# A change to a kernel

A Trainium2 kernel in raw Bass. Each change is traced through the code before it is run; then its result is given, and at the end why.

## The inputs

The reference program's inputs, by name, type and shape:

~~~text
x: float32 [2, 1024, 256]
cond_1024: float32 [2, 256]
L0_cond_weight: float32 [1, 256, 256, 1]
L0_ffn_weight: float32 [256, 256]
L0_ffn_aux_weight1: float32 [256, 256]
L0_ffn_aux_weight2: float32 [256, 256]
L0_ffn_bias: float32 [256]
L1_cond_Wq1: float32 [256, 256]
L1_cond_bq1: float32 [256]
L1_cond_Wq2: float32 [256, 256]
L1_cond_bq2: float32 [256]
L1_cond_Wk1: float32 [256, 256]
L1_cond_bk1: float32 [256]
L1_cond_Wk2: float32 [256, 256]
L1_cond_bk2: float32 [256]
L1_cond_Wv: float32 [512, 256]
L1_cond_bv: float32 [256]
L1_cond_alpha: float32 []
L1_ffn_clip_x: float32 [1]
L1_ffn_clip_down: float32 [1]
L1_ffn_w_gate: float32 [704, 256]
L1_ffn_w_up: float32 [704, 256]
L1_ffn_w_down: float32 [256, 704]
~~~

## The kernel

This version passes the check below. Parts that the changes do not touch are left out, as marked.

~~~python
import math
from contextlib import ExitStack
import concourse.bass as bass
from concourse import mybir
P = 128
B, L, D, I = 2, 1024, 256, 704
DC = D // P
NQ = L // D
TOK = B * L
NT = TOK // P
TPB = L // P
HALF = 512
NH = TOK // HALF
NG = NH
IF = I // P
IREST = I - IF * P
IC = IF + 1
QMAX = 127.0
MAGIC = 1.5 * 2.0 ** 23
MIX_SCALE = 1.0 / math.sqrt(D)
ATT_SCALE = 1.0 / math.sqrt(D)
F32 = mybir.dt.float32
F32R = mybir.dt.float32r
BF16 = mybir.dt.bfloat16
ALU = mybir.AluOpType
ACT = mybir.ActivationFunctionType
X_AXIS = mybir.AxisListType.X
R_MAX = bass.bass_isa.ReduceOp.max
assert 2 * IREST == P and DC == 2 and B == 2
def misc_schedule():
    extra = {}
# ... lines 32 to 34 left out
    extra[1].append(("rank", 0))
    for j, v in ((3, 12), (4, 13), (7, 14), (8, 15)):
        extra[j] = [("value", v)]
    extra[11], extra[12], extra[13], extra[14] = [("gate", 0)], [("gate", 1)], [("up", 0)], [("up", 1)]
    extra[NT + 2] = [("down", 0), ("down", 1)]
    order = []
    for j in range(NT + 3):
        if j >= 3:
            order.append(("out", j - 3))
        order += extra.get(j, [])
    return extra, order
def build_block(nc, x, cond, mix_w, l0_w, l0_a1, l0_a2, l0_bias, wq1, bq1, wq2, bq2, wk1, bk1, wk2, bk2,
                wv, bv, alpha, clip_x, clip_down, w_gate, w_up, w_down, out):
    extra, misc_order = misc_schedule()
    misc_at = {item: n for n, item in enumerate(misc_order)}
    def misc_reads(item):
        return sum(i[0] not in ("query", "value", "rank") for i in misc_order[:misc_at[item] + 1])
    units = [(i, tp * L) for tp in range(B) for i in range(IF)] + [(IF, 0)]
    NU = len(units)
    POOL_UNITS = range(1, NU - 2, 2)
    NPU = len(POOL_UNITS)
    def sums(u):
        return 3 if u == 0 else 2 * (u + 1)
    pieces = []
# ... lines 59 to 65 left out
    def upto(piece, stage, engine):
        return sum(q[stage] == engine for q in pieces[:pieces.index(piece) + 1])
    with ExitStack() as ctx:
        def sb(name, shape, dt, scope=ctx):
            return scope.enter_context(nc.sbuf_tensor(name, shape, dt))
        def sem(name):
            return ctx.enter_context(nc.semaphore(name))
        ident = sb("ident", [P, P], F32)
        identb = sb("identb", [P, P], BF16)
        ones = sb("ones", [P, P], F32)
# ... lines 76 to 81 left out
        VW = D + 2
# ... lines 83 to 89 left out
        on_s = sb("on_s", [P, 2, D], F32)
# ... lines 91 to 102 left out
        pth = sb("pth", [P, 2, TPB, P], F32R)
# ... lines 104 to 141 left out
                ptl = sb("ptl", [P, 2, TPB, P], F32R, inner)
# ... lines 143 to 148 left out
            sil = sb("sil", [P, 2, L], F32, scope)
            upc = sb("upc", [P, 2, L], F32, scope)
            yst = sb("yst", [P, NH, DC, HALF], F32, scope)
        ps = ctx.enter_context(nc.psum_tensor("ps", [P, 8, HALF], F32))
        MISC = 7
        EARLY_V = 12
        cs = {}
        at = 0
        for name, n in (("ss", 4), ("s2", 4), ("rt", 4), ("r0", 4), ("t0", 4), ("dn", 4), ("ucol", 2), ("wbcol", 2),
# ... lines 158 to 165 left out
        def col(name, i=0, n=1):
            a = cs[name][0] + i
            return small[:, a:a + n]
        def flat(t):
            return t.rearrange("p a b -> p (a b)")
        ld_rows, ld_scal, ld_y, ld_mix = sem("ld_rows"), sem("ld_scal"), sem("ld_y"), sem("ld_mix")
# ... lines 172 to 195 left out
        misc_ps, misc_used = sem("misc_ps"), sem("misc_used")
        s_ps, nb_ready, p_ready = sem("s_ps"), sem("nb_ready"), sem("p_ready")
        t_ps, pth_ready, ptl_ready = sem("t_ps"), sem("pth_ready"), sem("ptl_ready")
        o_ps, o_ready = sem("o_ps"), sem("o_ready")
# ... lines 200 to 204 left out
        gate_ps, up_ps, sil_ready, upc_ready = sem("gate_ps"), sem("up_ps"), sem("sil_ready"), sem("upc_ready")
        hid_dve, hid_pool = sem("hid_dve"), sem("hid_pool")
# ... lines 207 to 213 left out
        def square(w):
            return w.rearrange("(c p) n -> p c n", p=P)
        def x_rows(b, c):
            return x[b].rearrange("(c p q) f -> c p (q f)", p=P, q=NQ)[c]
        def half(n):
            return slice((n % 2) * HALF, (n % 2 + 1) * HALF)
        def hidden(u, s=slice(0, L)):
            i, t = units[u]
            return hid[:, i, t + s.start:t + s.stop] if i < IF else hidr[:, s]
        def piece_of(full, short, piece):
            n, i = piece[:2]
            s = slice(n * HALF, (n + 1) * HALF)
            return full[:, i, s] if i < IF else short[:, s]
        block = ctx.enter_context(nc.Block())
        @block.sync
        def _(sp):
            sp.dma_start(wl[:], mix_w.rearrange("a (c p) n z -> p (a c) (n z)", p=P)).then_inc(ld_mix, 16)
            sp.dma_start(xn[:, 0, 0, :], x_rows(0, 0)).then_inc(ld_x[0][0], 16)
            sp.dma_start(a1[:], square(l0_a1)).then_inc(ld_a1, 16)
            sp.dma_start(a2[:], square(l0_a2)).then_inc(ld_a2, 16)
            sp.dma_start(xn[:, 1, 0, :], x_rows(1, 0)).then_inc(ld_x[1][0], 16)
            sp.dma_start(wq2s[:], square(wq2)).then_inc(ld_qk, 16)
            sp.dma_start(wq1s[:], square(wq1)).then_inc(ld_q1, 16)
            sp.dma_start(wvf[:], wv.rearrange("(c p) n -> p c n", p=P)).then_inc(ld_v, 16)
            sp.wait_ge(g_ps, 1)
            sp.wait_ge(vec_ps, 1)
            for w, wn in ((w_gate, wgn), (w_up, wun)):
                sp.dma_start(wn[:, 0:IF, :], w[0:IF * P, :].rearrange("(c p) n -> p c n", p=P)).then_inc(ld_ffn, 16)
                for side in range(2):
                    sp.dma_start(wn[side * IREST:(side + 1) * IREST, IF, :], w[IF * P:I, :]).then_inc(ld_ffn, 16)
            sp.dma_start(wdn[:], w_down.rearrange("(c p) n -> p c n", p=P)).then_inc(ld_ffn, 16)
            for n in range(NH):
                b, q0 = n // 2, 2 * (n % 2)
                for oc in range(DC):
                    if n * DC + oc + 1 < NH * DC:
                        sp.wait_ge(y_ready, n * DC + oc + 1)
                    else:
                        sp.wait_ge(last_y_ready, 1)
                    sp.dma_start(out[b].rearrange("(c p q) f -> c p (q f)", p=P, q=NQ)[oc][:, q0 * D:(q0 + 2) * D],
                                 yst[:, n, oc, :]).then_inc(stored, 16)
            sp.wait_ge(stored, 16 * NH * DC)
        @block.scalar
        def _(act):
# ... lines 257 to 264 left out
            def copy(dst, src, ready):
                act.activation(dst, src, ACT.Copy).then_inc(ready, 1)
# ... lines 267 to 273 left out
            def x_hi(b):
                for c in range(DC):
                    act.wait_ge(ld_x[b][c], 16)
                    copy(xh[:, b, c, :], xn[:, b, c, :], xh_ready)
            def mixT_hi(b):
                act.wait_ge(wT_ps, b + 1)
                copy(wTh[:, b], ps[:, 4 + b, :], wTh_ready)
            def mixed_hi(n):
                for c in range(DC):
                    act.wait_ge(ct_ps, n * DC + c + 1)
                    copy(cth[:, n % 2, c, :], ps[:, c, :], cth_ready)
# ... lines 285 to 324 left out
            layer0_out(3)
            def query_hi(g, c, src):
                act.activation(xh[:, g // 2, c, half(g)], src, ACT.Identity, bias=col("ucol", c)).then_inc(qh_ready, 1)
            for c in range(DC):
                act.wait_ge(q0_ps, c + 1)
                query_hi(0, c, ps[:, c, :])
            def value_hi(v, bank):
                copy(vh[:, v, :], ps[:, bank, 0:D], vh_ready)
            def softmax(j):
                act.wait_ge(nb_ready, j + 1)
                if j >= 2:
                    act.wait_ge(t_ps, 2 * (j - 1))
                if j >= 4:
                    act.wait_ge(o_ready, j - 3)
                act.activation(prob[:, j % 2, :], ps[:, 2 * (j % 2):2 * (j % 2) + 2, :], ACT.Exp,
                               bias=col("nb", j % 2), scale=ATT_SCALE,
                               accum_out=col("ls", j % 4)).then_inc(p_ready, 1)
            def probT_hi(j):
                for a in range(2):
                    act.wait_ge(t_ps, 2 * j + a + 1)
                    if j >= 2:
                        act.wait_ge(o_ps, j - 1)
                    copy(pth[:, j % 2, a * 4:(a + 1) * 4, :], ps[:, 4 + a, :], pth_ready)
            def out_hi(j):
                act.wait_ge(misc_ps, misc_at[("out", j)] + 1)
                act.wait_ge(rcol_ready, DC)
                for c in range(DC):
                    ins = act.activation(outT[:, c, j * P:(j + 1) * P], ps[:, MISC, c * P:(c + 1) * P], ACT.Identity,
                                         bias=col("rcol", c * B + j // TPB))
                ins.then_inc(misc_used, 1)
            def extra_read(item):
                act.wait_ge(misc_ps, misc_at[item] + 1)
                if item[0] == "query":
                    query_hi(item[1], item[2], ps[:, MISC, :])
                elif item[0] == "value":
                    value_hi(item[1], MISC)
                else:
                    src = ps[:, MISC, :].bitcast(BF16)
                    kind, c = item
                    if kind == "down":
                        act.activation(downT[:, :, c * P:(c + 1) * P],
                                       src[:, 0:IC * P].rearrange("p (i n) -> p i n", i=IC),
                                       ACT.Copy).then_inc(misc_used, 1)
                    else:
                        act.activation((gateT if kind == "gate" else upT)[:, c, :], src[:, 0:I],
                                       ACT.Copy).then_inc(misc_used, 1)
            for v in range(EARLY_V):
                if v in (4, 8):
                    softmax(v // 4 - 1)
                act.wait_ge(v_ps, v + 1)
                value_hi(v, 4 + (v + 2) % 4)
            for j in range(1, NT + 3):
                if j >= 2 and j - 2 < NT:
                    probT_hi(j - 2)
                if j >= 3:
                    out_hi(j - 3)
                if 2 <= j < NT:
                    softmax(j)
                for item in extra.get(j, []):
                    if item[0] != "rank":
                        extra_read(item)
                if j == NT:
                    act.activation(col("junk"), ones[:, 0:1], ACT.Silu)
            def round_off(dst, src, clipped, count, ready):
                act.wait_ge(clipped, count)
                act.activation(dst, src, ACT.Identity, bias=-MAGIC).then_inc(ready, 1)
            def x_round(n):
                for c in range(DC):
                    s = slice(n * HALF, (n + 1) * HALF)
                    round_off(xq[:, c, s], outT[:, c, s], xclip_ready, n * DC + c + 1, xq_ready)
            x_round(0)
            x_round(1)
            act.wait_ge(scales_ready, 1)
            def silu(u, s):
                act.activation(sil[:, u % 2, s], flat(ps[:, 4 * (u % 2):4 * (u % 2) + 2, :])[:, s], ACT.Silu,
                               scale=gus[:, units[u][0]:units[u][0] + 1]).then_inc(sil_ready, 1)
            for u, (i, _) in enumerate(units[:-1]):
                act.wait_ge(gate_ps, sums(u))
                if u >= 2:
                    act.wait_ge(hid_dve if u % 2 == 0 else hid_pool, u // 2)
                silu(u, slice(0, L))
                if u in POOL_UNITS:
                    act.wait_ge(up_ps, sums(u))
                    act.activation(upc[:, (u // 2) % 2, :], flat(ps[:, 6:8, :]), ACT.Copy,
                                   scale=gus[:, IC + i:IC + i + 1]).then_inc(upc_ready, 1)
                if u in (1, 3):
                    x_round(2 + u // 2)
            act.wait_ge(hid_dve, NU // 2)
            for a in range(2):
                act.wait_ge(gate_ps, 2 * NU - 1 + a)
                silu(NU - 1, slice(a * HALF, (a + 1) * HALF))
            def rows_out(n, ocs=range(DC)):
                for oc in ocs:
                    act.wait_ge(y_ps, n * DC + oc + 1)
                    copy(yst[:, n, oc, :], ps[:, 4 + 2 * (n % 2) + oc, :], y_ready)
# ... lines 420 to 435 left out
        def _(dve):
            steps = [0]
            def link(ins):
                steps[0] += 1
                ins.then_inc(dve_step, 1)
                dve.wait_ge(dve_step, steps[0])
            def low(dst, src, hi, ready):
                dve.tensor_tensor(dst, src, hi.bitcast(F32), ALU.subtract).then_inc(ready, 1)
            dve.memset(ones[:], 1.0).then_inc(ones_ready, 1)
# ... lines 445 to 476 left out
            def mixed_lo(n):
                for c in range(DC):
                    dve.wait_ge(cth_ready, n * DC + c + 1)
                    low(ctl[:, n % 2, c, :], ps[:, c, :], cth[:, n % 2, c, :], ctl_ready)
# ... lines 481 to 526 left out
            layer0_add(3)
            def query_lo(g, c, src):
                dve.wait_ge(qh_ready, g * DC + c + 1)
                dve.scalar_tensor_tensor(out=xl[:, g // 2, c, half(g)], in0=src, scalar=col("ucol", c),
                                         in1=xh[:, g // 2, c, half(g)].bitcast(F32), op0=ALU.add,
                                         op1=ALU.subtract).then_inc(ql_ready, 1)
            for c in range(DC):
                query_lo(0, c, ps[:, c, :])
            def value_lo(v, bank):
                dve.wait_ge(vh_ready, v + 1)
                dve.tensor_scalar(tcol[:, v:v + 1], ps[:, bank, D:D + 1], col("bb0"), None, ALU.add)
                low(vl[:, v, :], ps[:, bank, 0:D], vh[:, v, :], vl_ready)
            def row_max(j):
                dve.wait_ge(s_ps, j + 1)
                if j >= 2:
                    dve.wait_ge(p_ready, j - 1)
                link(dve.tensor_reduce(col("mx", j % 2), flat(ps[:, 2 * (j % 2):2 * (j % 2) + 2, :]), X_AXIS, ALU.max))
                link(dve.tensor_tensor(col("m2", j % 2), col("mx", j % 2), tcol[:, j:j + 1], ALU.add))
                dve.tensor_scalar(col("nb", j % 2), col("m2", j % 2), tcol[:, j:j + 1], -ATT_SCALE, ALU.subtract,
                                  ALU.mult).then_inc(nb_ready, 1)
            def probT_lo(j):
                for a in range(2):
                    dve.wait_ge(pth_ready, 2 * j + a + 1)
                    low(flat(ptl[:, j % 2, a * 4:(a + 1) * 4, :]), ps[:, 4 + a, :],
                        flat(pth[:, j % 2, a * 4:(a + 1) * 4, :]), ptl_ready)
            def attention_out(j):
                dve.wait_ge(p_ready, j + 1)
                link(dve.reciprocal(col("rl", j % 2), col("ls", j % 4)))
                dve.wait_ge(o_ps, j + 1)
                if j >= 2:
                    dve.wait_ge(misc_ps, misc_at[("out", j - 2)] + 1)
                dve.tensor_scalar(on_s[:, j % 2, :], ps[:, 6, (j % 2) * D:(j % 2 + 1) * D], col("rl", j % 2), None,
                                  ALU.mult).then_inc(o_ready, 1)
            def out_max(j):
                dve.wait_ge(misc_used, misc_reads(("out", j)))
                dve.tensor_reduce(amax[:, j:j + 1], outT[:, :, j * P:(j + 1) * P], mybir.AxisListType.XY, ALU.max,
                                  apply_absolute_value=True).then_inc(am_ready, 1)
            def ffn_weight_scales(k):
                dve.wait_ge(ld_ffn, 16 * 7)
                s, wn = ((slice(0, IC), wgn), (slice(IC, 2 * IC), wun), (slice(2 * IC, 2 * IC + DC), wdn))[k]
                link(dve.tensor_reduce(wmax[:, s], wn[:], X_AXIS, ALU.max, apply_absolute_value=True))
                link(dve.tensor_scalar(wsc[:, s], wmax[:, s], 1.0 / QMAX, None, ALU.mult))
                dve.reciprocal(winv[:, s], wsc[:, s]).then_inc(winv_ready, 1)
            def rank_one():
                dve.wait_ge(ea_ready, B)
                link(dve.tensor_scalar(col("se", 0, 2), col("ea", 0, 2), float(L), None, ALU.mult))
                link(dve.reciprocal(col("re", 0, 2), col("se", 0, 2)))
                link(dve.tensor_tensor(col("re", 0, 2), col("re", 0, 2), col("ea", 0, 2), ALU.mult))
                dve.wait_ge(ld_scal, 48)
                link(dve.tensor_scalar(col("nap", 0, 2), col("re", 0, 2), scal[:, 0:1], -1.0, ALU.mult, ALU.mult))
                link(dve.tensor_scalar(col("coef", 0, 2), col("nap", 0, 2), float(L), 1.0, ALU.mult, ALU.add))
                xs = col("xs", 0, 8).rearrange("p (b h c) -> p b h c", b=B, h=2)
                link(dve.tensor_tensor(col("xsum", 0, 4).rearrange("p (b c) -> p b c", b=B), xs[:, :, 0, :],
                                       xs[:, :, 1, :], ALU.add))
                for b in range(B):
                    into = [col(v, 0, 4).rearrange("p (c b) -> p c b", b=B)[:, :, b] for v in ("vx", "vc")]
                    dve.tensor_scalar(into[0], col("xsum", b * DC, DC), col("nap", b), None,
                                      ALU.mult).then_inc(vxc_ready, 1)
                    dve.tensor_scalar(into[1], cols[:, C_COND + b * DC:C_COND + (b + 1) * DC], col("coef", b), None,
                                      ALU.mult).then_inc(vxc_ready, 1)
                dve.wait_ge(sige_ready, 1)
                link(dve.tensor_scalar(col("sg", 0, 2), col("ew", 0, 2), 1.0, None, ALU.add))
                link(dve.reciprocal(col("sg", 0, 2), col("sg", 0, 2)))
                link(dve.tensor_scalar(col("sg127", 0, 2), col("sg", 0, 2), 1.0 / QMAX, None, ALU.mult))
# ... lines 591 to 593 left out
                    dve.wait_ge(vl_ready, v + 1)
                    row_max(v // 4)
            rank_one()
            for j in range(1, NT + 3):
                items = [i for i in extra.get(j, []) if i[0] in ("query", "value", "rank")]
                def extra_lo(item):
                    dve.wait_ge(misc_ps, misc_at[item] + 1)
                    if item[0] == "query":
                        query_lo(item[1], item[2], ps[:, MISC, :])
                    elif item[0] == "value":
                        value_lo(item[1], MISC)
                    else:
                        for c in range(DC):
                            dve.scalar_tensor_tensor(out=col("rcol", c * B, B), in0=col("coef", 0, 2),
                                                     scalar=cols[:, C_BV + c:C_BV + c + 1],
                                                     in1=ps[:, MISC, 2 * c:2 * c + 2],
                                                     op0=ALU.mult, op1=ALU.add).then_inc(rcol_ready, 1)
                if j in (2, EARLY_V):
                    dve.wait_ge(vl_ready, EARLY_V if j == 2 else NT)
                if j >= 2 and j - 2 < NT:
                    probT_lo(j - 2)
                if 2 <= j < NT:
                    row_max(j)
                if j >= 3:
                    out_max(j - 3)
                if j >= 2 and j - 2 < NT:
                    attention_out(j - 2)
                for item in items:
                    extra_lo(item)
                if j in (4, 5, 6):
                    ffn_weight_scales(j - 4)
            dve.wait_ge(am_ready, NT)
            dve.tensor_reduce(col("am"), amax[:], X_AXIS, ALU.max).then_inc(am_ready, 1)
            dve.wait_ge(ama_ready, 1)
            link(dve.tensor_scalar(col("sx"), col("ama"), col("sg127", 0), None, ALU.mult))
            link(dve.reciprocal(col("ix"), col("sx")))
            def quantise(t, inv, ready):
                link(dve.tensor_scalar(t, t, inv, MAGIC, ALU.mult, ALU.add))
                dve.tensor_scalar(t, t, MAGIC + QMAX, MAGIC - QMAX - 1.0, ALU.min, ALU.max).then_inc(ready, 1)
            def x_quantise(n):
                for c in range(DC):
                    quantise(outT[:, c, n * HALF:(n + 1) * HALF], col("ix"), xclip_ready)
            x_quantise(0)
            dve.tensor_scalar(gus[:], wsc[:, 0:12], col("sx"), None, ALU.mult).then_inc(scales_ready, 1)
            x_quantise(1)
            dve.wait_ge(scales_ready, 1)
            def multiply(u, s=slice(0, L)):
                i, k = units[u][0], u % 2
                dve.scalar_tensor_tensor(out=hidden(u, s), in0=flat(ps[:, 4 * k + 2:4 * k + 4, :])[:, s],
                                         scalar=gus[:, IC + i:IC + i + 1], in1=sil[:, k, s], op0=ALU.mult,
                                         op1=ALU.mult).then_inc(hid_dve, 1)
            def hidden_max(u, s=slice(0, L), at_col=None):
                at_col = u if at_col is None else at_col
                dve.tensor_reduce(hmax[:, at_col:at_col + 1], hidden(u, s), X_AXIS, ALU.max,
                                  apply_absolute_value=True).then_inc(hm_ready, 1)
            for u in range(0, NU - 1, 2):
                dve.wait_ge(sil_ready, u + 1)
                dve.wait_ge(up_ps, sums(u))
                multiply(u)
                if u >= 2:
                    dve.wait_ge(hid_pool, u // 2)
                    hidden_max(u - 1)
                dve.wait_ge(hid_dve, u // 2 + 1)
                hidden_max(u)
                if u in (0, 2):
                    x_quantise(2 + u // 2)
            dve.wait_ge(sil_ready, NU - 1)
            dve.wait_ge(up_ps, 2 * (NU - 1))
            multiply(NU - 2)
            dve.wait_ge(hid_dve, NU // 2 + 1)
            hidden_max(NU - 2)
            for a in range(2):
                s = slice(a * HALF, (a + 1) * HALF)
                dve.wait_ge(sil_ready, NU + a)
                dve.wait_ge(up_ps, 2 * NU - 1 + a)
                multiply(NU - 1, s)
                dve.wait_ge(hid_dve, NU // 2 + 2 + a)
                hidden_max(NU - 1, s, NU - 1 + a)
            dve.wait_ge(hm_ready, NU + 1)
            dve.tensor_reduce(col("hm"), hmax[:], X_AXIS, ALU.max).then_inc(hm_ready, 1)
            dve.wait_ge(hma_ready, 1)
# ... lines 675 to 677 left out
            def down_out(n):
                for c in range(DC):
                    dve.wait_ge(yT_ps, n * DC + c + 1)
                    t = x1T[:, n, c, :]
                    dve.scalar_tensor_tensor(out=t, in0=ps[:, 2 * (n % 2) + c, :], scalar=col("dsc", c), in1=t,
                                             op0=ALU.mult, op1=ALU.add).then_inc(yT_ready, 1)
# ... lines 684 to 703 left out
        def _(pool):
# ... lines 705 to 717 left out
            def link(ins):
                steps[0] += 1
                ins.then_inc(pool_step, 1)
                pool.wait_ge(pool_step, steps[0])
            def x1_lo(n):
                for c in range(DC):
                    pool.wait_ge(x1h_ready, n * DC + c + 1)
                    pool.tensor_tensor(x1l[:, n // 2, c, half(n)], x1T[:, n, c, :],
                                       x1h[:, n // 2, c, half(n)].bitcast(F32), ALU.subtract).then_inc(x1l_ready, 1)
# ... lines 727 to 732 left out
            for k, wn in enumerate((wgn, wun, wdn)):
# ... lines 734 to 736 left out
                for i in range(IC if k < 2 else DC):
# ... lines 738 to 742 left out
                    pool.tensor_scalar(w8[k][:, i * width:(i + 1) * width], w, -MAGIC, 1.0, ALU.add,
                                       ALU.mult).then_inc(w8_ready, 1)
            pool.wait_ge(am_ready, NT + 1)
            pool.partition_all_reduce(col("ama"), col("am"), P, R_MAX).then_inc(ama_ready, 1)
            pool.wait_ge(ama_ready, 1)
            for u in POOL_UNITS:
                pool.wait_ge(sil_ready, u + 1)
                pool.wait_ge(upc_ready, u // 2 + 1)
                pool.tensor_tensor(hidden(u), upc[:, (u // 2) % 2, :], sil[:, 1, :], ALU.mult).then_inc(hid_pool, 1)
            pool.wait_ge(hid_pool, NPU)
            pool.wait_ge(hm_ready, NU + 2)
            pool.partition_all_reduce(col("hma"), col("hm"), P, R_MAX).then_inc(hma_ready, 1)
            pool.wait_ge(ih_ready, 1)
# ... lines 756 to 767 left out
        def _(pe):
            def square_T(bank, w):
                for i in range(DC):
                    for o in range(DC):
                        last = pe.transpose(ps[:, bank, i * D + o * P:i * D + (o + 1) * P], w[:, o, i * P:(i + 1) * P],
                                            ident[:])
                return last
            def square_mm(bank, aT, b):
                for m in range(DC):
                    for k in range(DC):
                        last = pe.matmul(ps[:, bank, m * D:(m + 1) * D], aT[:, k, m * P:(m + 1) * P], b[:, k, :],
                                         start=(k == 0), stop=(k == DC - 1))
                return last
            def three_passes(dst, operands, before=None):
                passes = [p for ah, al, bh, bl in operands for p in ((ah, bh), (ah, bl), (al, bh))]
                for n, (a, b) in enumerate(passes):
                    if before:
                        before(n)
                    last = pe.matmul(dst, a, b, start=(n == 0), stop=(n == len(passes) - 1))
                return last
# ... lines 788 to 879 left out
            def query(g, c, bank):
                b = g // 2
                pe.wait_ge(x1l_ready, DC * (g + 1))
                return three_passes(ps[:, bank, :], [(gh[:, k, c * P:(c + 1) * P], gl[:, k, c * P:(c + 1) * P],
                                                      x1h[:, b, k, half(g)], x1l[:, b, k, half(g)])
                                                     for k in range(DC)])
# ... lines 886 to 889 left out
            def value(v, bank):
                b, t = v // TPB, slice((v % TPB) * P, (v % TPB + 1) * P)
                if v % 4 == 0:
                    pe.wait_ge(x1l_ready, DC * (v // 4 + 1))
                return three_passes(ps[:, bank, 0:VW], [(x1h[:, b, k, t], x1l[:, b, k, t], wvh[:, k, :], wvl[:, k, :])
                                                        for k in range(DC)])
            def scores(j):
                b, t = j // TPB, slice((j % TPB) * P, (j % TPB + 1) * P)
                pe.wait_ge(ql_ready, DC * (j // 4 + 1))
                if j == 0:
                    pe.wait_ge(x1l_ready, DC * 2)
                if j < 2:
                    pe.wait_ge(tanh_ready, DC * NH)
                else:
                    pe.wait_ge(p_ready, j - 1)
                for a in range(2):
                    s = slice(a * HALF, (a + 1) * HALF)
                    last = three_passes(ps[:, 2 * (j % 2) + a, :],
                                        [(xh[:, b, k, t], xl[:, b, k, t], x1h[:, b, k, s], x1l[:, b, k, s])
                                         for k in range(DC)])
                last.then_inc(s_ps, 1)
            def prob_T(j):
                pe.wait_ge(p_ready, j + 1)
                for a in range(2):
                    if j == 0:
                        pe.wait_ge(vl_ready, EARLY_V)
                    else:
                        pe.wait_ge(ptl_ready, 2 * j + a - 1)
                    for k in range(4):
                        last = pe.transpose(ps[:, 4 + a, k * P:(k + 1) * P],
                                            prob[:, j % 2, (4 * a + k) * P:(4 * a + k + 1) * P], ident[:])
                    last.then_inc(t_ps, 1)
            def attend(j):
                b = j // TPB
                if j >= 2:
                    pe.wait_ge(o_ready, j - 1)
                if j % TPB == 0:
                    pe.wait_ge(vl_ready, max(TPB * (b + 1), EARLY_V))
                pe.wait_ge(ptl_ready, 2 * j + 1)
                def before(n):
                    if n == 12:
                        pe.wait_ge(ptl_ready, 2 * j + 2)
                three_passes(ps[:, 6, (j % 2) * D:(j % 2 + 1) * D],
                             [(pth[:, j % 2, k, :], ptl[:, j % 2, k, :], vh[:, b * TPB + k, :], vl[:, b * TPB + k, :])
                              for k in range(TPB)], before).then_inc(o_ps, 1)
            def misc_turn(item):
                if misc_at[item] == 0:
                    pe.wait_ge(vl_ready, EARLY_V)
                    return
                kind, *at_ = misc_order[misc_at[item] - 1]
                if kind == "query":
                    pe.wait_ge(ql_ready, DC * at_[0] + at_[1] + 1)
                elif kind == "value":
                    pe.wait_ge(vl_ready, at_[0] + 1)
                elif kind == "rank":
                    pe.wait_ge(rcol_ready, DC)
                else:
                    pe.wait_ge(misc_used, misc_reads((kind, *at_)))
            def out_T(j):
                misc_turn(("out", j))
                pe.wait_ge(o_ready, j + 1)
                for c in range(DC):
                    last = pe.transpose(ps[:, MISC, c * P:(c + 1) * P], on_s[:, j % 2, c * P:(c + 1) * P], ident[:])
                last.then_inc(misc_ps, 1)
            def ffn_weight_T(kind, c):
                k = {"gate": 0, "up": 1, "down": 2}[kind]
                pe.wait_ge(w8_ready, {"gate": IC, "up": 2 * IC, "down": 2 * IC + DC}[kind])
                dst = ps[:, MISC, :].bitcast(BF16)
                for i in range(IC):
                    if k < 2:
                        m = P if i < IF else IREST
                        last = pe.transpose(dst[:, i * P:i * P + m], w8[k][0:m, i * D + c * P:i * D + (c + 1) * P],
                                            identb[0:m, 0:m])
                    elif i < IF:
                        last = pe.transpose(dst[:, i * P:(i + 1) * P], w8[k][:, c * I + i * P:c * I + (i + 1) * P],
                                            identb[:])
                    else:
                        pe.transpose(dst[:, i * P:(i + 1) * P], w8[k][:, (c + 1) * I - P:(c + 1) * I], identb[:])
                        last = pe.transpose(dst[0:IREST, i * P:(i + 1) * P], w8[k][:, (c + 1) * I - IREST:(c + 1) * I],
                                            identb[:])
                return last
            def do_extra(item):
                misc_turn(item)
                if item[0] == "query":
                    last = query(item[1], item[2], MISC)
                elif item[0] == "value":
                    last = value(item[1], MISC)
                elif item[0] == "rank":
                    last = rank_columns()
                else:
                    last = ffn_weight_T(*item)
                last.then_inc(misc_ps, 1)
            for v in range(EARLY_V):
# ... lines 983 to 985 left out
                if v == 2:
                    pe.wait_ge(x1T_ready, DC * NH)
                if v in (4, 8):
                    scores(v // 4 - 1)
# ... lines 990 to 992 left out
            def rank_columns():
                pe.wait_ge(vxc_ready, 2 * B)
                for m in range(DC):
                    for k in range(DC):
                        for n, (w, v) in enumerate(((wvf[:, DC + k, :], "vx"), (wvf[:, k, :], "vc"))):
                            last = pe.matmul(ps[:, MISC, 2 * m:2 * m + 2], w[:, m * P:(m + 1) * P], col(v, k * B, B),
                                             start=(k == 0 and n == 0), stop=(k == DC - 1 and n == 1))
                return last
            for j in range(1, NT + 3):
                if 2 <= j < NT:
                    scores(j)
                if j >= 3:
                    out_T(j - 3)
                items = extra.get(j, [])
                if j >= 2 and j - 2 < NT:
                    attend(j - 2)
                for item in items[:1]:
                    do_extra(item)
                if j - 1 < NT:
                    prob_T(j - 1)
                for item in items[1:]:
                    do_extra(item)
            def ffn_half(u, g, a):
                i, t0 = units[u]
                k = u % 2
                for side in range(1 if i < IF else 2):
                    lo, m = (0, P) if i < IF else (side * IREST, IREST)
                    t = t0 + side * L + a * HALF
                    pe.wait_ge(xq_ready, DC * (t // HALF + 1))
                    for c in range(DC):
                        last = pe.matmul(ps[lo:lo + m, 4 * k + 2 * g + a, :], (gateT, upT)[g][:, c, i * P:i * P + m],
                                         xq[:, c, t:t + HALF], start=(c == 0), stop=(c == DC - 1))
                return last.then_inc(up_ps if g else gate_ps, 1)
            for a in range(2):
                for u in range(2):
                    for g in range(2):
                        if u == 1 and g == 1 and a == 0:
                            pe.wait_ge(misc_used, misc_reads(misc_order[-1]))
                        ffn_half(u, g, a)
            for u in range(2, NU - 1):
                pe.wait_ge(sil_ready, u - 1)
                for a in range(2):
                    ffn_half(u, 0, a)
                pe.wait_ge(hid_dve if u % 2 == 0 else upc_ready, u // 2)
                for a in range(2):
                    ffn_half(u, 1, a)
            pe.wait_ge(sil_ready, NU - 2)
            pe.wait_ge(hid_dve, NU // 2)
            for a in range(2):
                for g in range(2):
                    ffn_half(NU - 1, g, a)
            def down(n):
                b = n // 2
                if n == 0:
                    pe.wait_ge(hid_dve, NU // 2 + 3)
                def product(i, c):
                    dst = ps[:, 2 * (n % 2) + c, :]
                    if i < IF:
                        return pe.matmul(dst, downT[:, i, c * P:(c + 1) * P], hq[:, i, n * HALF:(n + 1) * HALF],
                                         start=(i == 0), stop=False)
                    side = slice(b * IREST, (b + 1) * IREST)
                    return pe.matmul(dst, downT[side, IF, c * P:(c + 1) * P], hqr[side, half(n)], start=False,
                                     stop=True).then_inc(yT_ps, 1)
                def piece_ready(i):
                    q = [q for q in pieces if q[:2] == (n, i)]
                    if q:
                        pe.wait_ge(hq_ready[q[0][3]], upto(q[0], 3, q[0][3]))
                if n == 0:
                    for i in range(IC):
                        piece_ready(i)
                        for c in range(DC):
                            product(i, c)
                else:
                    for c in range(DC):
                        if n >= 2:
                            pe.wait_ge(yT_ready, (n - 2) * DC + c + 1)
                        for i in range(IC):
                            if c == 0:
                                piece_ready(i)
                            product(i, c)
# ... lines 1073 to 1088 left out
INPUTS = ["x", "cond_1024", "L0_cond_weight", "L0_ffn_weight", "L0_ffn_aux_weight1", "L0_ffn_aux_weight2",
# ... lines 1090 to 1092 left out
def kernel(**inputs):
# ... lines 1094 to 1098 left out
    for name in INPUTS:
# ... lines 1100 to 1103 left out
        args.append(nc.dram_tensor(f"in_{name}", a.shape, mybir.dt.from_np(a.dtype), kind="ExternalInput").ap())
    args.append(nc.dram_tensor("result", (B, L, D), F32, kind="ExternalOutput").ap())
# ... lines 1106 to 1109 left out
~~~

## The check

Each version is built for the chip and then run in the instruction-level simulator with its race detector on. The run must end, and the outputs must be finite and agree with the reference within bounds. A version can fail by a data race, a semaphore race, a deadlock, NaN or inf, wrong values, a read of memory that it has not written, or a refusal by the build. The simulator fills memory that was never written with NaN and refuses most reads of bytes that still belong to an earlier tile.

## Change 1, to the kernel above

~~~diff
--- before.py
+++ after.py
@@ -35,13 +35,13 @@
     extra[1].append(("rank", 0))
     for j, v in ((3, 12), (4, 13), (7, 14), (8, 15)):
         extra[j] = [("value", v)]
-    extra[11], extra[12], extra[13], extra[14] = [("gate", 0)], [("gate", 1)], [("up", 0)], [("up", 1)]
-    extra[NT + 2] = [("down", 0), ("down", 1)]
+    extra[11], extra[12], extra[13] = [("gate", 0)], [("gate", 1)], [("up", 0)]
     order = []
-    for j in range(NT + 3):
+    for j in range(NT):
         if j >= 3:
             order.append(("out", j - 3))
         order += extra.get(j, [])
+    order += [("out", NT - 3), ("out", NT - 2), ("down", 0), ("out", NT - 1), ("down", 1), ("up", 1)]
     return extra, order
 def build_block(nc, x, cond, mix_w, l0_w, l0_a1, l0_a2, l0_bias, wq1, bq1, wq2, bq2, wk1, bk1, wk2, bk2,
                 wv, bv, alpha, clip_x, clip_down, w_gate, w_up, w_down, out):
@@ -51,8 +51,9 @@
         return sum(i[0] not in ("query", "value", "rank") for i in misc_order[:misc_at[item] + 1])
     units = [(i, tp * L) for tp in range(B) for i in range(IF)] + [(IF, 0)]
     NU = len(units)
-    POOL_UNITS = range(1, NU - 2, 2)
-    NPU = len(POOL_UNITS)
+    POOL_UNITS = [1, 3, 5, 7]
+    def units_upto(u, on_pool):
+        return sum((v in POOL_UNITS) == on_pool for v in range(u + 1))
     def sums(u):
         return 3 if u == 0 else 2 * (u + 1)
     pieces = []
@@ -151,6 +152,9 @@
             yst = sb("yst", [P, NH, DC, HALF], F32, scope)
         ps = ctx.enter_context(nc.psum_tensor("ps", [P, 8, HALF], F32))
         MISC = 7
+        own_bank = {("down", 0): 4, ("down", 1): 5, ("up", 1): 6}
+        def probT_bank(j, a):
+            return a + (4 if j < NT - 1 else 0)
         EARLY_V = 12
         cs = {}
         at = 0
@@ -224,6 +228,9 @@
             n, i = piece[:2]
             s = slice(n * HALF, (n + 1) * HALF)
             return full[:, i, s] if i < IF else short[:, s]
+        def multiplied(u):
+            pool_has_it = u in POOL_UNITS
+            return hid_pool if pool_has_it else hid_dve, units_upto(u, pool_has_it)
         block = ctx.enter_context(nc.Block())
         @block.sync
         def _(sp):
@@ -344,7 +351,7 @@
                     act.wait_ge(t_ps, 2 * j + a + 1)
                     if j >= 2:
                         act.wait_ge(o_ps, j - 1)
-                    copy(pth[:, j % 2, a * 4:(a + 1) * 4, :], ps[:, 4 + a, :], pth_ready)
+                    copy(pth[:, j % 2, a * 4:(a + 1) * 4, :], ps[:, probT_bank(j, a), :], pth_ready)
             def out_hi(j):
                 act.wait_ge(misc_ps, misc_at[("out", j)] + 1)
                 act.wait_ge(rcol_ready, DC)
@@ -359,7 +366,7 @@
                 elif item[0] == "value":
                     value_hi(item[1], MISC)
                 else:
-                    src = ps[:, MISC, :].bitcast(BF16)
+                    src = ps[:, own_bank.get(item, MISC), :].bitcast(BF16)
                     kind, c = item
                     if kind == "down":
                         act.activation(downT[:, :, c * P:(c + 1) * P],
@@ -373,18 +380,25 @@
                     softmax(v // 4 - 1)
                 act.wait_ge(v_ps, v + 1)
                 value_hi(v, 4 + (v + 2) % 4)
-            for j in range(1, NT + 3):
-                if j >= 2 and j - 2 < NT:
+            for j in range(1, NT):
+                if j >= 2:
                     probT_hi(j - 2)
                 if j >= 3:
                     out_hi(j - 3)
-                if 2 <= j < NT:
+                if j >= 2:
                     softmax(j)
                 for item in extra.get(j, []):
                     if item[0] != "rank":
                         extra_read(item)
-                if j == NT:
-                    act.activation(col("junk"), ones[:, 0:1], ACT.Silu)
+            probT_hi(NT - 2)
+            probT_hi(NT - 1)
+            out_hi(NT - 3)
+            act.activation(col("junk"), ones[:, 0:1], ACT.Silu)
+            for item in misc_order[misc_at[("out", NT - 2)]:]:
+                if item[0] == "out":
+                    out_hi(item[1])
+                else:
+                    extra_read(item)
             def round_off(dst, src, clipped, count, ready):
                 act.wait_ge(clipped, count)
                 act.activation(dst, src, ACT.Identity, bias=-MAGIC).then_inc(ready, 1)
@@ -392,8 +406,8 @@
                 for c in range(DC):
                     s = slice(n * HALF, (n + 1) * HALF)
                     round_off(xq[:, c, s], outT[:, c, s], xclip_ready, n * DC + c + 1, xq_ready)
-            x_round(0)
-            x_round(1)
+            for n in range(NH):
+                x_round(n)
             act.wait_ge(scales_ready, 1)
             def silu(u, s):
                 act.activation(sil[:, u % 2, s], flat(ps[:, 4 * (u % 2):4 * (u % 2) + 2, :])[:, s], ACT.Silu,
@@ -401,15 +415,16 @@
             for u, (i, _) in enumerate(units[:-1]):
                 act.wait_ge(gate_ps, sums(u))
                 if u >= 2:
-                    act.wait_ge(hid_dve if u % 2 == 0 else hid_pool, u // 2)
+                    act.wait_ge(*multiplied(u - 2))
                 silu(u, slice(0, L))
                 if u in POOL_UNITS:
+                    m = units_upto(u, True) - 1
                     act.wait_ge(up_ps, sums(u))
-                    act.activation(upc[:, (u // 2) % 2, :], flat(ps[:, 6:8, :]), ACT.Copy,
+                    if m >= 2:
+                        act.wait_ge(hid_pool, m - 1)
+                    act.activation(upc[:, m % 2, :], flat(ps[:, 4 * (u % 2) + 2:4 * (u % 2) + 4, :]), ACT.Copy,
                                    scale=gus[:, IC + i:IC + i + 1]).then_inc(upc_ready, 1)
-                if u in (1, 3):
-                    x_round(2 + u // 2)
-            act.wait_ge(hid_dve, NU // 2)
+            act.wait_ge(*multiplied(NU - 3))
             for a in range(2):
                 act.wait_ge(gate_ps, 2 * NU - 1 + a)
                 silu(NU - 1, slice(a * HALF, (a + 1) * HALF))
@@ -547,7 +562,7 @@
             def probT_lo(j):
                 for a in range(2):
                     dve.wait_ge(pth_ready, 2 * j + a + 1)
-                    low(flat(ptl[:, j % 2, a * 4:(a + 1) * 4, :]), ps[:, 4 + a, :],
+                    low(flat(ptl[:, j % 2, a * 4:(a + 1) * 4, :]), ps[:, probT_bank(j, a), :],
                         flat(pth[:, j % 2, a * 4:(a + 1) * 4, :]), ptl_ready)
             def attention_out(j):
                 dve.wait_ge(p_ready, j + 1)
@@ -594,7 +609,7 @@
                     dve.wait_ge(vl_ready, v + 1)
                     row_max(v // 4)
             rank_one()
-            for j in range(1, NT + 3):
+            for j in range(1, NT):
                 items = [i for i in extra.get(j, []) if i[0] in ("query", "value", "rank")]
                 def extra_lo(item):
                     dve.wait_ge(misc_ps, misc_at[item] + 1)
@@ -610,18 +625,24 @@
                                                      op0=ALU.mult, op1=ALU.add).then_inc(rcol_ready, 1)
                 if j in (2, EARLY_V):
                     dve.wait_ge(vl_ready, EARLY_V if j == 2 else NT)
-                if j >= 2 and j - 2 < NT:
+                if j >= 2:
                     probT_lo(j - 2)
-                if 2 <= j < NT:
                     row_max(j)
                 if j >= 3:
                     out_max(j - 3)
-                if j >= 2 and j - 2 < NT:
+                if j >= 2:
                     attention_out(j - 2)
                 for item in items:
                     extra_lo(item)
                 if j in (4, 5, 6):
                     ffn_weight_scales(j - 4)
+            probT_lo(NT - 2)
+            probT_lo(NT - 1)
+            out_max(NT - 3)
+            attention_out(NT - 2)
+            attention_out(NT - 1)
+            out_max(NT - 2)
+            out_max(NT - 1)
             dve.wait_ge(am_ready, NT)
             dve.tensor_reduce(col("am"), amax[:], X_AXIS, ALU.max).then_inc(am_ready, 1)
             dve.wait_ge(ama_ready, 1)
@@ -635,7 +656,8 @@
                     quantise(outT[:, c, n * HALF:(n + 1) * HALF], col("ix"), xclip_ready)
             x_quantise(0)
             dve.tensor_scalar(gus[:], wsc[:, 0:12], col("sx"), None, ALU.mult).then_inc(scales_ready, 1)
-            x_quantise(1)
+            for n in range(1, NH):
+                x_quantise(n)
             dve.wait_ge(scales_ready, 1)
             def multiply(u, s=slice(0, L)):
                 i, k = units[u][0], u % 2
@@ -646,28 +668,27 @@
                 at_col = u if at_col is None else at_col
                 dve.tensor_reduce(hmax[:, at_col:at_col + 1], hidden(u, s), X_AXIS, ALU.max,
                                   apply_absolute_value=True).then_inc(hm_ready, 1)
-            for u in range(0, NU - 1, 2):
+            due = []
+            for u in range(NU - 1):
+                if u in POOL_UNITS:
+                    due.append(u)
+                    continue
                 dve.wait_ge(sil_ready, u + 1)
                 dve.wait_ge(up_ps, sums(u))
                 multiply(u)
-                if u >= 2:
-                    dve.wait_ge(hid_pool, u // 2)
-                    hidden_max(u - 1)
-                dve.wait_ge(hid_dve, u // 2 + 1)
-                hidden_max(u)
-                if u in (0, 2):
-                    x_quantise(2 + u // 2)
-            dve.wait_ge(sil_ready, NU - 1)
-            dve.wait_ge(up_ps, 2 * (NU - 1))
-            multiply(NU - 2)
-            dve.wait_ge(hid_dve, NU // 2 + 1)
-            hidden_max(NU - 2)
+                for v in [v for v in due if v <= u - 1] + [u]:
+                    dve.wait_ge(*multiplied(v))
+                    hidden_max(v)
+                due = [v for v in due if v > u - 1]
+            for v in due:
+                dve.wait_ge(*multiplied(v))
+                hidden_max(v)
             for a in range(2):
                 s = slice(a * HALF, (a + 1) * HALF)
                 dve.wait_ge(sil_ready, NU + a)
                 dve.wait_ge(up_ps, 2 * NU - 1 + a)
                 multiply(NU - 1, s)
-                dve.wait_ge(hid_dve, NU // 2 + 2 + a)
+                dve.wait_ge(hid_dve, units_upto(NU - 1, False) + a)
                 hidden_max(NU - 1, s, NU - 1 + a)
             dve.wait_ge(hm_ready, NU + 1)
             dve.tensor_reduce(col("hm"), hmax[:], X_AXIS, ALU.max).then_inc(hm_ready, 1)
@@ -745,11 +766,11 @@
             pool.wait_ge(am_ready, NT + 1)
             pool.partition_all_reduce(col("ama"), col("am"), P, R_MAX).then_inc(ama_ready, 1)
             pool.wait_ge(ama_ready, 1)
-            for u in POOL_UNITS:
+            for m, u in enumerate(POOL_UNITS):
                 pool.wait_ge(sil_ready, u + 1)
-                pool.wait_ge(upc_ready, u // 2 + 1)
-                pool.tensor_tensor(hidden(u), upc[:, (u // 2) % 2, :], sil[:, 1, :], ALU.mult).then_inc(hid_pool, 1)
-            pool.wait_ge(hid_pool, NPU)
+                pool.wait_ge(upc_ready, m + 1)
+                pool.tensor_tensor(hidden(u), upc[:, m % 2, :], sil[:, u % 2, :], ALU.mult).then_inc(hid_pool, 1)
+            pool.wait_ge(hid_pool, len(POOL_UNITS))
             pool.wait_ge(hm_ready, NU + 2)
             pool.partition_all_reduce(col("hma"), col("hm"), P, R_MAX).then_inc(hma_ready, 1)
             pool.wait_ge(ih_ready, 1)
@@ -913,10 +934,10 @@
                 for a in range(2):
                     if j == 0:
                         pe.wait_ge(vl_ready, EARLY_V)
-                    else:
+                    elif j < NT - 1:
                         pe.wait_ge(ptl_ready, 2 * j + a - 1)
                     for k in range(4):
-                        last = pe.transpose(ps[:, 4 + a, k * P:(k + 1) * P],
+                        last = pe.transpose(ps[:, probT_bank(j, a), k * P:(k + 1) * P],
                                             prob[:, j % 2, (4 * a + k) * P:(4 * a + k + 1) * P], ident[:])
                     last.then_inc(t_ps, 1)
             def attend(j):
@@ -936,7 +957,7 @@
                 if misc_at[item] == 0:
                     pe.wait_ge(vl_ready, EARLY_V)
                     return
-                kind, *at_ = misc_order[misc_at[item] - 1]
+                kind, *at_ = [i for i in misc_order[:misc_at[item]] if i not in own_bank][-1]
                 if kind == "query":
                     pe.wait_ge(ql_ready, DC * at_[0] + at_[1] + 1)
                 elif kind == "value":
@@ -954,7 +975,7 @@
             def ffn_weight_T(kind, c):
                 k = {"gate": 0, "up": 1, "down": 2}[kind]
                 pe.wait_ge(w8_ready, {"gate": IC, "up": 2 * IC, "down": 2 * IC + DC}[kind])
-                dst = ps[:, MISC, :].bitcast(BF16)
+                dst = ps[:, own_bank.get((kind, c), MISC), :].bitcast(BF16)
                 for i in range(IC):
                     if k < 2:
                         m = P if i < IF else IREST
@@ -969,7 +990,8 @@
                                             identb[:])
                 return last
             def do_extra(item):
-                misc_turn(item)
+                if item not in own_bank:
+                    misc_turn(item)
                 if item[0] == "query":
                     last = query(item[1], item[2], MISC)
                 elif item[0] == "value":
@@ -998,19 +1020,27 @@
                             last = pe.matmul(ps[:, MISC, 2 * m:2 * m + 2], w[:, m * P:(m + 1) * P], col(v, k * B, B),
                                              start=(k == 0 and n == 0), stop=(k == DC - 1 and n == 1))
                 return last
-            for j in range(1, NT + 3):
-                if 2 <= j < NT:
+            for j in range(1, NT):
+                if j >= 2:
                     scores(j)
                 if j >= 3:
                     out_T(j - 3)
                 items = extra.get(j, [])
-                if j >= 2 and j - 2 < NT:
+                if j >= 2:
                     attend(j - 2)
                 for item in items[:1]:
                     do_extra(item)
-                if j - 1 < NT:
-                    prob_T(j - 1)
+                prob_T(j - 1)
                 for item in items[1:]:
+                    do_extra(item)
+            prob_T(NT - 1)
+            out_T(NT - 3)
+            attend(NT - 2)
+            attend(NT - 1)
+            for item in misc_order[misc_at[("out", NT - 2)]:]:
+                if item[0] == "out":
+                    out_T(item[1])
+                else:
                     do_extra(item)
             def ffn_half(u, g, a):
                 i, t0 = units[u]
@@ -1023,28 +1053,30 @@
                         last = pe.matmul(ps[lo:lo + m, 4 * k + 2 * g + a, :], (gateT, upT)[g][:, c, i * P:i * P + m],
                                          xq[:, c, t:t + HALF], start=(c == 0), stop=(c == DC - 1))
                 return last.then_inc(up_ps if g else gate_ps, 1)
+            def up_read(u):
+                return (upc_ready, units_upto(u, True)) if u in POOL_UNITS else multiplied(u)
             for a in range(2):
                 for u in range(2):
                     for g in range(2):
-                        if u == 1 and g == 1 and a == 0:
+                        if u == 1 and g == 0 and a == 0:
                             pe.wait_ge(misc_used, misc_reads(misc_order[-1]))
                         ffn_half(u, g, a)
             for u in range(2, NU - 1):
                 pe.wait_ge(sil_ready, u - 1)
                 for a in range(2):
                     ffn_half(u, 0, a)
-                pe.wait_ge(hid_dve if u % 2 == 0 else upc_ready, u // 2)
+                pe.wait_ge(*up_read(u - 2))
                 for a in range(2):
                     ffn_half(u, 1, a)
             pe.wait_ge(sil_ready, NU - 2)
-            pe.wait_ge(hid_dve, NU // 2)
+            pe.wait_ge(*up_read(NU - 3))
             for a in range(2):
                 for g in range(2):
                     ffn_half(NU - 1, g, a)
             def down(n):
                 b = n // 2
                 if n == 0:
-                    pe.wait_ge(hid_dve, NU // 2 + 3)
+                    pe.wait_ge(hid_dve, units_upto(NU - 1, False) + 1)
                 def product(i, c):
                     dst = ps[:, 2 * (n % 2) + c, :]
                     if i < IF:
~~~

### Trace

**Step 1. Hunks in order.**
- `misc_schedule`: `("up", 1)` leaves j=14. The tail becomes out13, out14, down0, out15, down1, up1.
- `POOL_UNITS = [1, 3, 5, 7]`, plus `units_upto`.
- `own_bank` gives down0, down1 and up1 the PSUM banks 4, 5 and 6. `probT_bank` puts j=15 in banks 0 and 1.
- `multiplied` returns a semaphore and a count.
- ACT: new bank in `probT_hi` and `extra_read`; loop cut at NT with a written-out tail; all `x_round` early; new `silu` and `upc` waits.
- DVE: new bank in `probT_lo`; tail written out; `x_quantise` grouped; `due` list for `hidden_max`.
- Pool: indices by m.
- PE: `prob_T(15)` drops its `ptl_ready` wait; `misc_turn` skips own-bank items; tail `prob_T(15)`, `out_T(13)`, `attend(14)`, `attend(15)`, then the misc items; FFN `misc_used` wait moves to u=1, g=0; `up_read` added.

**Step 2. Misc order.** With NT=16, the PE loop ends at j=15 with `scores(15)`, `out_T(12)`, `attend(13)`, `prob_T(14)`. The tail issues out13, out14, down0, out15, down1, up1. ACT reads out13 and then walks the same list. `misc_at` therefore matches the order of the `misc_ps` increments, and `misc_reads` matches the order of the `misc_used` increments. For out15, `misc_turn` filters out down0 and finds out14, the last user of bank 7. Lines 32 to 34 are left out; the tail does not rest on them.

**Step 3. `prob_T(15)` in banks 0 and 1.** Does anything still read `scores(14)` there? `prob_T(15)` has `pe.wait_ge(p_ready, j + 1)`, which is 16. That means softmax 14 and 15 are finished, and `row_max(14)` preceded softmax 14 through `nb_ready`. Banks 0 and 1 are free, so the removed `ptl_ready` wait is not needed for them. `pth[:, 1]` is rewritten after `o_ps` reaches 14, so `attend(13)` has finished; `ptl[:, 1]` follows through `pth_ready`.

**Step 4. Own banks.** down0 and down1 write banks 4 and 5 after `attend(15)`, whose `before` waits for `ptl_ready` 32, so every probT read of those banks is over. up1 writes bank 6 after `out_T(15)`, which waits for `o_ready` 16, so `attention_out(15)` has read bank 6. These three placements hold.

**Step 5. Tail deadlock.** `out_T(13)` needs `o_ready` 14, from `attention_out(13)` in the DVE loop. `out_max(13)` needs `out_hi(13)`, which needs `out_T(13)`. `attention_out(14)` needs `o_ps` 15, and `out_T(14)` then needs `o_ready` 15. `attention_out(15)` needs `o_ps` 16 and the `misc_ps` of out13. No cycle appears.

**Step 6. Bank 6 under two adjacent attends.** `attend(j)` writes `ps[:, 6, (j % 2) * D:(j % 2 + 1) * D]`: even j takes columns 0–255 and odd j takes 256–511 of one 2 KiB bank. Its own guard is `pe.wait_ge(o_ready, j - 1)`, which covers only `attention_out(j - 2)`. What kept `attention_out(j - 1)` away from `attend(j)` before?

In the old loop at trip j, `out_T(j - 3)` came before `attend(j - 2)`. Trip 3: `out_T(0)` waits for `o_ready` 1 before `attend(1)`. Trip 9: `out_T(6)` waits for 7 before `attend(7)`. Trip 17: `out_T(14)` waits for 15 before `attend(15)`. So DVE had always read the other half before PE wrote the bank again.

In the new tail, `out_T(13)` waits for `o_ready` 14 before `attend(14)`, which is enough there. Then `attend(15)` follows directly. It waits for `o_ready` 14, which is already true, then `ptl_ready` 31 and, at n=12, 32.

**Step 7. Does DVE order close it instead?** The DVE tail is `probT_lo(14)`, `probT_lo(15)`, `out_max(13)`, `attention_out(14)`. `ptl_ready` 32 is posted before `attention_out(14)`, so neither `ptl_ready` wait covers that read. `attention_out(14)` waits for `p_ready` 15, `o_ps` 15 and the `misc_ps` of out12. `o_ps` 15 comes from the last matmul of `attend(14)`. From that point DVE may read `ps[:, 6, 0:256]` while PE runs the 24 matmuls of `attend(15)` into `ps[:, 6, 256:512]`. No semaphore orders the two.

The bytes are disjoint, but both use all four quadrants of bank 6. The Trainium skill's PSUM page says that a TensorE write and a VectorE read of one bank and quadrant collide even at disjoint columns, and that guarding must go by bank. The finished sum of `attend(14)` is not cleared by the new `start`, which clears bits and not data; the fault is the concurrent access.

**Step 8. `upT[:, 1]` before its read.** `ffn_half(0, 1, 0)` now comes before any explicit wait on up1. It waits for `xq_ready` 2, which `x_round(0)` posts on ACT behind the up1 copy. The PSUM page calls the ScalarE queue strict FIFO, so that copy precedes. The `misc_used` wait at u=1, g=0 covers banks 4 to 7.

**Step 9. FFN counts.** NU=11 and the DVE units are 0, 2, 4, 6, 8, 9, 10. `multiplied(8)` is (`hid_dve`, 5), equal to the old `NU // 2`. `units_upto(10, False)` is 7, so the last waits are 7 and 8 as before, and `down` waits for 8. `upc` at m=2 waits for `hid_pool` 1, which frees slot 0. `up_read(7)` is (`upc_ready`, 4). `hidden_max` still posts 12 increments: at u=2 it handles 1 and 2, at u=8 it handles 7 and 8, at u=9 only 9. Grouping `x_quantise` adds no dependence on ACT.

**Step 10. Weighing.** Steps 2 to 5, 8 and 9 leave no fault. Step 6 leaves an unordered TensorE write and VectorE read in bank 6, with `attention_out(14)` becoming ready just as `attend(15)` may start, so overlap is very likely. The expected failure is a PSUM bank conflict reported as a data race. The doubt is whether the detector judges by bank or only by bytes.

Verdict before the run: it fails with a data race (chance of passing: 24 in 100).

### Result

The version failed with a data race.

~~~text
PsumBankConflict: PSUM bank conflict (core 0): DVE READ(ps) and the earlier PE WRITE(ps) both use PSUM bank 6, partitions 0-31, and nothing orders them: the earlier instruction is PE instruction #1130 and engine DVE is only synchronized with PE instructions through #1110.
Prior Instruction I-2810 :  PE Matmult out=[dt.float32@ps_set+3328:[[4096, 128], [1, 256]]] in=[dt.float32r@vl_set+3584:[[4096, 128], [1, 256]], dt.float32r@pth_set+1792:[[2048, 128], [1, 128]]] start_tensor_calc=False stop_tensor_calc=False tile_size=(128, 128) tile_position=(0, 0) 
Current Instruction I-1096 : DVE TensorScalarPtr wait:S[misc_ps]>=27 out=[dt.float32@on_s_set:[[512, 128], [1, 256]]] in=[dt.float32@ps_set+3072:[[4096, 128], [1, 256]], dt.float32@small_set+93:[[160, 128], [1, 1]]] op0=AluOpType.mult reverse0=False op1=AluOpType.bypass reverse1=False apply_transpose=False is_tensor_scalar_addr=False is_scalar_tensor_tensor=False is_tensor_tensor_scan=False negate_second_output=False  update:S[o_ready]++1
~~~

## Trying a fix

Steps 6 and 7 found it: `on_s_set` at offset 0 and `ps_set+3072` mark `attention_out(14)`, while `ps_set+3328` with `pth_set+1792` marks `attend(15)`. PE #1130 lies past #1110, DVE's last synchronized point. `attend(15)` must wait for `o_ready` 15.

~~~diff
--- before.py
+++ after.py
@@ -943,6 +943,6 @@
             def attend(j):
                 b = j // TPB
-                if j >= 2:
-                    pe.wait_ge(o_ready, j - 1)
+                if j >= 1:
+                    pe.wait_ge(o_ready, j)
                 if j % TPB == 0:
                     pe.wait_ge(vl_ready, max(TPB * (b + 1), EARLY_V))
~~~

`attend(15)` now starts only after `attention_out(14)` has read bank 6. That read needs `o_ps` 15, `p_ready` 15 and out12's `misc_ps`, and `out_max(13)` before it needs only out13, so no cycle forms. For attends 1 to 14, `out_T(j - 1)` already waited for the same count. The remaining risk is a later fault in the FFN waits or in memory shared through left-out lines; the printed counts agree, so a pass is likely. Chance of passing: 88 in 100.

The patched version passed the check.

The pass confirms that ordering `attention_out(14)` before `attend(15)` cures the reported fault; the patched version was not run on a chip. For attends 1 to 14 the count repeats an existing wait. It gives up the overlap of `attend(15)` with `out_max(13)`, `attention_out(14)` and the second half of `probT_lo(15)`. Issuing `out_T(14)` between `attend(14)` and `attend(15)` would supply the same wait (not run).

## Why change 1 failed

The deciding rule is in the Trainium skill's PSUM page and in the message: accesses of two engines must be ordered by bank and quadrant, not by bytes. Before the change, `out_T(14)` stood ahead of `attend(15)`, and its `pe.wait_ge(o_ready, j + 1)` supplied the order.

By that page the fault is real on a chip too: where the two accesses overlap in time, `PSUM_COLLISION` is raised and colliding reads mostly return wrong data (not run).

The trace in hindsight. The verdict before the run was right, and by the real cause: steps 6 and 7 decided it, and both hold. Recounts agree: 8 tiles times 3 passes give 24 matmuls; `hid_dve` ends at 8; `hidden_max` posts 12; `multiplied(8)` gives 5. The result settles step 10's doubt: the checker judges by bank, since the reported columns are disjoint. The patched version's pass also bears out, for the check only, that the parts weighed in steps 2 to 5, 8 and 9 hide no other failure. Step 2 noted the left-out schedule lines without resting on them.

To carry over. When a loop tail is written out and its calls reordered, list for each pair of now-adjacent PSUM writers the waits that the calls formerly between them supplied, and check the accesses of other engines anywhere in the same bank and quadrants.
